# A change to a kernel

A Trainium2 kernel in raw Bass. Each change is traced through the code before it is run; then its result is given, and at the end why.

## The inputs

From the reference program:

~~~python
kernel_name = 'mk_adaln_ffn_d1_seqx_r4_560e10'
~~~

The reference program's inputs, by name, type and shape:

~~~text
x: float32 [16, 256, 256]
condB_zX: float32 [16]
condB_zY: float32 [16]
condB_zR: float32 [16]
L0_ffn_ln1_w: float32 [256]
L0_ffn_ln1_b: float32 [256]
L0_ffn_in_proj_w: float32 [768, 256]
L0_ffn_in_proj_b: float32 [768]
L0_ffn_out_proj_w: float32 [256, 256]
L0_ffn_out_proj_b: float32 [256]
L0_ffn_ln2_w: float32 [256]
L0_ffn_ln2_b: float32 [256]
L0_ffn_router_w: float32 [8, 256]
L0_ffn_w1: float32 [8, 256, 512]
L0_ffn_w2: float32 [8, 512, 256]
~~~

## The kernel

This version passes the check below. Parts that the changes do not touch are left out, as marked.

~~~python
from contextlib import ExitStack
import concourse.bass as bass
from concourse import mybir
P = 128
F32 = mybir.dt.float32
F32R = mybir.dt.float32r
BF16 = mybir.dt.bfloat16
I32 = mybir.dt.int32
U32 = mybir.dt.uint32
ALU = mybir.AluOpType
ACT = mybir.ActivationFunctionType
AX = mybir.AxisListType.X
EPS = 1e-5
def adaln_moe_block(nc, x, zX, zY, zR, ln1_w, ln1_b, in_w, in_b, out_w, out_b, ln2_w, ln2_b,
                    router_w, w1, w2, out):
    S, B, H = x.shape
    NH, D = 16, H // 16
    E, _, F = w1.shape
    HC, FC = H // P, F // P
    G = B // P * S
    FEW = 4
    ORDER = [(c, p) for a, b in ((0, FEW), (FEW, S)) for c in range(B // P) for p in range(a, b)]
    AGAIN = S + FEW
    KV = S + 2 * FEW
    ENDS = (5, 9, 13, 18, 23, 27, G)
    GROUPS = [range(a, b) for a, b in zip((0,) + ENDS, ENDS)]
    NG = len(GROUPS)
    GMAX = max(len(r) for r in GROUPS)
    FIRST = [0] + [2 * e - (E - 1) for e in ENDS[:-1]] + [2 * G + E - 1]
    ALL = FIRST[NG]
    TMAX = max(b - a for a, b in zip(FIRST, FIRST[1:]))
    CAP = G * P + 2 * P
    ROW = H + 1 + E
    RING = 10
    NX = 6
    NY = 4
    SCALE = float(D) ** -0.5
    DU = 8
    AHEAD = 4
    TP = 4
    NPV = 3
    ctx = ExitStack()
    with ctx:
        def sb(name, shape, dt=F32):
            return ctx.enter_context(nc.sbuf_tensor(name, shape, dt))
        def psum(name):
            return ctx.enter_context(nc.psum_tensor(name, [P, 512], F32))
        def sem(name):
            return ctx.enter_context(nc.semaphore(name))
        def pair(name):
            return [sem(f"{name}{i}") for i in range(2)]
        xs_d = nc.dram_tensor("xs_d", [E * (CAP + P), ROW], F32).ap()
# ... lines 53 to 101 left out
        odd = sb("odd", [P, GMAX * E])
        sums = sb("sums", [P, (GMAX + 1) * E])
        slot_row = sb("slot_row", [P, 2, G], U32)
        pre_row = sb("pre_row", [P, E], U32)
        tab = sb("tab", [P, ALL], I32)
        iota_i = tab[:, 0:TMAX + 3 * E + 1]
        tabr = sb("tabr", [P, ALL], I32)
        tabw_1 = sb("tabw_1", [P, 2 * (ALL // 2 + 1)], I32)
        tabw = tabw_1[:, 1:ALL + 1]
        passed = sb("passed", [P, 44])
        apart = tt[:, 1, 0:(TMAX + E - 1) // E, :].rearrange("p a b -> p (a b)").bitcast(I32)
        live = sb("live", [P, TMAX])
        xin = sb("xin", [P, NX, ROW])
        zrow = xp[:, :, :].rearrange("p i h -> p (i h)")[:, 0:ROW]
        y = sb("y", [P, NY, H])
        xT = sb("xT", [P, HC * P])
        hm_hmT = sb("hm_hmT", [P, 2 * F])
        hm, hmT = hm_hmT[:, 0:F], hm_hmT[:, F:2 * F]
        b_tr, b_qk, b_v, b_at, b_x, b_h, b_t, b_y = [psum(n) for n in
            ("b_tr", "b_qk", "b_v", "b_at", "b_x", "b_h", "b_t", "b_y")]
        names = """const_ready params_in z_in win_in bias_in wT_ready wT_sb wr_sb bias_split bias_lo_in alpha_ready
            w1_in w2_in
            sums_ready scaled du_ready stats1 stats2 rstd1 rstd2 xhat1 xhat2 hT_ready hT_sb h2T_ready h2T_sb
            qkv_ready qk_sb v_sb sc_ready exp_ready pv_piece pv_used aT_sb o_ready x1_ready lg_ready lg_sb
            rt_sub rt_exp rt_m rt_cum rt_cum_sb slots_ready tab_ready pre_ready
            x_tr xT_sb h_ready gelu_done hT2_ready hmT_sb y_ready y_sb pre_done
            dve_chain pool_chain""".split()
        s = {n: sem(n) for n in names}
        x_in, y_added = pair("x_in"), pair("y_added")
        x1_added = [sem(f"x1_added{i}") for i in range(4)]
        xin_in = [sem(f"xin_in{i}") for i in range(NX)]
        scattered = [sem(f"scattered{i}") for i in range(NG)]
        NCOPY = 4
        copied = [sem(f"copied{i}") for i in range(NCOPY)]
        wraw = kv[:, 0:8, :]
        wrraw = kv[0:E, 16, :]
        braw = kv[0:1, 17:21, :]
        blo = pv_prod[0:1, 0, :].bitcast(F32R)
        NPIECE = [p // TP + 1 for c, p in ORDER]
        PIECES = [sum(NPIECE[:g]) for g in range(G + 1)]
        NPLACES = 2 + S // TP
        ROUTE = {GROUPS[r][-1] + 4: r for r in range(NG - 1)}
        PER = 2
        SCATTER = {}
        for g, r in ROUTE.items():
            for i, step in enumerate(GROUPS[r]):
                SCATTER[g + 2 + i // PER, i % PER] = step
        PREFIX = (G - AHEAD - 1, G - AHEAD, G - 2, G - 1)
        PLACES = {0: (), 1: (0,), 2: (0, 1), 3: (0, 1, 2), 4: (0, 0, 1, 2)}
        WANT = [0] * 13 + [2] * 7 + [1] * 2 + [2] * 10 + [1] * 3
        def group_of(j):
            return [r for r in range(NG) if j >= FIRST[r]][-1]
        def scattered_by(r):
            return max([g for (g, n), step in SCATTER.items() if step == GROUPS[r][-1]] + [G + 3 if r == NG - 1 else 0])
        SLOTS = {(g, n): [] for g in range(-AHEAD, G + 3) for n in range(NPLACES)}
        at = -1
        for g in range(G + 3):
            for n in PLACES[WANT[g]]:
                if scattered_by(group_of(max(at + 3, 0))) < g:
                    SLOTS[g, n].append(at)
                    at += 1
        LEFT = range(at, ALL)
        TAIL = FIRST[NG - 1]
        def projected_late(g):
            return g > AGAIN
        W1_FROM = 1
        W2_FROM = 3
        def runs(g0, n):
            out, g = [], g0
            while g < g0 + n:
                k = min(g0 + n - g, RING - g % RING)
                out.append((g, g % RING, k))
                g += k
            return out
        def done_in(g):
            return [j for n in range(NPLACES) for j in SLOTS.get((g, n), ()) if j >= 1]
        def added_to(j):
            return y_added[j % 2], 16 * (j // 2 + 1)
        def half_of(g):
            return ORDER[g]
        def keys_at(g, t):
            c, _ = ORDER[g]
            return S + t if c and t < 2 * FEW else t
        def values_at(g, t):
            return KV + keys_at(g, t)
        block = ctx.enter_context(nc.Block())
        @block.sync
        def _(sp):
            def col(a):
                return a.rearrange("(k p) -> p k", p=P)
            for i, a in enumerate((zX, zY, zR)):
                sp.dma_start(z[:, i, :], a.rearrange("(o n) -> o n", o=1).to_broadcast([P, S])).then_inc(s["z_in"], 16)
            def load(g):
                c, p = half_of(g)
                i = g % 2
                if g >= 2:
                    sp.wait_ge(s["du_ready"], g - 1)
                sp.dma_start(xp[:, i, 1:H + 1], x[p, c * P:(c + 1) * P, :]).then_inc(x_in[i], 16)
                up, dn = xud[:, i, 0, :], xud[:, i, 1, :]
                first = up[0:1, :], x[p, 1:2, :]
                last = dn[P - 1:P, :], x[p, B - 2:B - 1, :]
                if c == 0:
                    sp.dma_start(first[0], first[1]).then_inc(x_in[i], 16)
                    sp.dma_start(up[1:P - 1, :], x[p, 0:P - 2, :]).then_inc(x_in[i], 16)
                    sp.dma_start(up[P - 1:P, :], x[p, P - 2:P - 1, :]).then_inc(x_in[i], 16)
                    sp.dma_start(dn, x[p, 1:P + 1, :]).then_inc(x_in[i], 16)
                else:
                    sp.dma_start(up, x[p, c * P - 1:(c + 1) * P - 1, :]).then_inc(x_in[i], 16)
                    sp.dma_start(dn[0:P - 2, :], x[p, c * P + 1:(c + 1) * P - 1, :]).then_inc(x_in[i], 16)
                    sp.dma_start(dn[P - 2:P - 1, :], x[p, (c + 1) * P - 1:(c + 1) * P, :]).then_inc(x_in[i], 16)
                    sp.dma_start(last[0], last[1]).then_inc(x_in[i], 16)
            load(0)
            sp.dma_start(braw[:, 0:3, :], in_b.rearrange("(o t h) -> o t h", o=1, h=H)).then_inc(s["bias_in"], 16)
            sp.dma_start(braw[:, 3:4, :], out_b.rearrange("(o t h) -> o t h", o=1, h=H)).then_inc(s["bias_in"], 16)
            sp.dma_start(wraw[:, 0:6, :], in_w.rearrange("(t p) h -> p t h", p=P)).then_inc(s["win_in"], 16)
            sp.dma_start(wraw[:, 6:8, :], out_w.rearrange("(t p) h -> p t h", p=P)).then_inc(s["win_in"], 16)
            sp.dma_start(wrraw, router_w).then_inc(s["win_in"], 16)
            load(1)
            for i, a in enumerate((ln1_w, ln1_b, ln2_w, ln2_b)):
                sp.dma_start(ln[:, i, :], col(a), allow_slow_non_contiguous=True).then_inc(s["params_in"], 16)
            sp.wait_ge(s["bias_split"], 2)
            sp.dma_start(bias[1:2, :].bitcast(F32), blo.bitcast(F32)).then_inc(s["bias_lo_in"], 16)
            def copy_x(i):
                n = S * B // NCOPY
                sp.dma_start(out_rows[i * n:(i + 1) * n, :],
                             x.rearrange("s b h -> (s b) h")[i * n:(i + 1) * n, :]).then_inc(copied[i], 16)
            def tile_in(j):
                if j in FIRST:
                    r = group_of(j)
                    sp.wait_ge(s["tab_ready"], r + 1)
                    sp.wait_ge(scattered[r], 32 * len(GROUPS[r]))
                if j == TAIL:
                    sp.wait_ge(s["pre_done"], 16 * E)
                if j >= NX:
                    sp.wait_ge(*added_to(j - NX))
                row = sp.value_load(tabr[0:1, j:j + 1], min_val=0, max_val=E * CAP - P)
                sp.dma_start(xin[:, j % NX, :], xs_d[bass.ds(row, P), :]).then_inc(xin_in[j % NX], 16)
            def slot(j):
                if j == -1:
                    tile_in(0)
                    tile_in(1)
                if j + 3 < ALL:
                    tile_in(j + 3)
            def place(g, n):
                for j in SLOTS[g, n]:
                    slot(j)
            for g in range(-AHEAD, G + 3):
                if 2 <= g + AHEAD + 1 < G:
                    load(g + AHEAD + 1)
                if 0 <= g - W1_FROM < E:
                    e = g - W1_FROM
                    sp.dma_start(w1_s[:, e * HC * F:(e + 1) * HC * F].rearrange("p (k f) -> p k f", k=HC),
                                 w1[e].rearrange("(k p) f -> p k f", p=P)).then_inc(s["w1_in"], 16)
                if 0 <= g - W2_FROM < E:
                    e = g - W2_FROM
                    sp.dma_start(w2_s[:, e * FC * H:(e + 1) * FC * H].rearrange("p (k h) -> p k h", k=FC),
                                 w2[e].rearrange("(k p) h -> p k h", p=P)).then_inc(s["w2_in"], 16)
                if g % 2 and 0 <= (g + 1) // 2 < NCOPY:
                    copy_x((g + 1) // 2)
                for n in range(NPLACES):
                    place(g, n)
            for j in LEFT:
                slot(j)
            for i in range(NCOPY):
                sp.wait_ge(copied[i], 16)
            for i in range(4):
                sp.wait_ge(x1_added[i], 16 * (G // 4))
            for j in (ALL - 2, ALL - 1):
                sp.wait_ge(*added_to(j))
        @block.gpsimd
        def _(pool):
            links = [0]
            def link(ins):
                links[0] += 1
                ins.then_inc(s["pool_chain"], 1)
                pool.wait_ge(s["pool_chain"], links[0])
            link(pool.memset(power[:, :], -0.5))
            link(pool.memset(ident[:, :], 0.0))
            pool.affine_select(out=ident[:, :], in_=ident[:, :], compare_op=ALU.not_equal, fill=1.0, base=0,
                               pattern=[[-1, P]], channel_multiplier=1).then_inc(s["const_ready"], 1)
            pool.wait_ge(s["z_in"], 16 * 3)
            link(pool.tensor_tensor(alpha[:, 0, :], z[:, 0, :], z[:, 1, :], ALU.add))
            link(pool.tensor_scalar(alpha[:, 0, :], alpha[:, 0, :], -2.0, None, ALU.mult))
            link(pool.tensor_tensor(alpha[:, 0, :], alpha[:, 0, :], z[:, 2, :], ALU.add))
            pool.tensor_scalar(alpha[:, 1, :], z[:, 2, :], -1.0, None, ALU.mult).then_inc(s["alpha_ready"], 1)
            def later_constants():
                link(pool.memset(ones_b[:, :], 1.0))
                pool.affine_select(out=lower[:, :], in_=ones_b[:, :], compare_op=ALU.is_gt, fill=0.0, base=0,
                                   pattern=[[1, P]], channel_multiplier=-1).then_inc(s["const_ready"], 1)
                pool.memset(ones_r[:, :].bitcast(F32), 1.0).then_inc(s["const_ready"], 1)
                links_of = [pool.iota(iota_i[:, 0:TMAX], [[1, TMAX]], base=0, channel_multiplier=0),
                            pool.iota(iota_i[:, TMAX:TMAX + E], [[CAP, E]], base=P, channel_multiplier=0),
                            pool.iota(iota_i[:, TMAX + E:TMAX + 2 * E], [[CAP, E]], base=P - 1, channel_multiplier=-1),
                            pool.iota(iota_i[:, TMAX + 2 * E:TMAX + 3 * E], [[P, E]], base=E * CAP, channel_multiplier=1),
                            pool.iota(iota_i[:, TMAX + 3 * E:TMAX + 3 * E + 1], [[1, 1]], base=0, channel_multiplier=1),
                            *[pool.iota(idt[:, g:g + n], [[B, n]], base=p * B + c * P, channel_multiplier=1)
                              for g, c, p, n in ((0, 0, 0, FEW), (FEW, 1, 0, FEW), (2 * FEW, 0, FEW, S - FEW), (AGAIN, 1, FEW, S - FEW))]]
                links_of.append(pool.iota(tabw_1[:, :].rearrange("p (a b) -> p a b", b=2), [[16, ALL // 2 + 1], [0, 2]],
                                          base=0, channel_multiplier=0))
                link(links_of[-1])
                pool.tensor_copy(iota_f[:, :], iota_i[:, :]).then_inc(s["const_ready"], 1)
            def neighbours(g):
                i = g % 2
                pool.wait_ge(x_in[i], 80 * (g // 2 + 1))
                link(pool.tensor_copy(xp[:, i, 0:H + 2:H + 1], xp[:, i, 2:H:H - 3]))
                link(pool.tensor_tensor(xud[:, i, 0, :], xud[:, i, 0, :], xud[:, i, 1, :], ALU.add))
                pool.tensor_tensor(xud[:, i, 1, :], xp[:, i, 0:H], xp[:, i, 2:H + 2], ALU.add).then_inc(s["sums_ready"], 1)
            def diffuse(g):
                i = g % 2
                d = du[:, g % DU, :]
                pool.wait_ge(s["scaled"], 3 * (g + 1))
                link(pool.tensor_tensor(d, d, xp[:, i, 1:H + 1], ALU.mult))
                link(pool.tensor_tensor(d, d, xud[:, i, 0, :], ALU.add))
                pool.tensor_tensor(d, d, xud[:, i, 1, :], ALU.add).then_inc(s["du_ready"], 1)
            def deviation(g, k):
                pool.wait_ge(s[("stats1", "stats2")[k]], g + 1)
                i = g % 2
                link(pool.tensor_scalar(rstd[:, k, i:i + 1], mv[:, k, i, 1:2], EPS, None, ALU.add))
                pool.tensor_tensor(rstd[:, k, i:i + 1], rstd[:, k, i:i + 1], power[:, :], ALU.pow).then_inc(s[("rstd1", "rstd2")[k]], 1)
            def scatter(g):
                r = [r for r in range(NG) if g in GROUPS[r]][0]
                if g == GROUPS[r][0]:
                    pool.wait_ge(s["slots_ready"], r + 1)
                for k in range(2):
                    pool.indirect_dma_start(xs_d, bass.IndirectOffsetOnAxis(ap=slot_row[:, k, g:g + 1], axis=0),
                                            ring[:, g % RING, :], None).then_inc(scattered[r], 16)
            def prefix(i):
                if i == 0:
                    link(pool.memset(zrow, 0.0))
                    link(pool.tensor_copy(zrow[:, H:H + 1].bitcast(I32), idt[:, 0:1]))
                    pool.wait_ge(s["pre_ready"], 1)
                for e in (2 * i, 2 * i + 1):
                    pool.indirect_dma_start(xs_d, bass.IndirectOffsetOnAxis(ap=pre_row[:, e:e + 1], axis=0),
                                            zrow, None).then_inc(s["pre_done"], 16)
            def add_x1(g):
                c, p = half_of(g)
                pool.wait_ge(s["x1_ready"], g + 1)
                if c == 0 and p % (S // NCOPY) == 0:
                    pool.wait_ge(copied[p // (S // NCOPY)], 16)
                pool.dma_start(out[p, c * P:(c + 1) * P, :], x1[:, g % 4, :], accum_op=ALU.add).then_inc(x1_added[g % 4], 16)
            def add_y(j):
                pool.wait_ge(s["y_sb"], j + 1)
                if j in FIRST:
                    for i in range(4):
                        pool.wait_ge(x1_added[i], 16 * len([g for g in range(ENDS[group_of(j)]) if g % 4 == i]))
                if j >= LEFT[0]:
                    behind = pool.value_load(tabw[0:1, j:j + 1], min_val=16, max_val=16 * ALL)
                    pool.wait_ge(y_added[(j - 1) % 2], behind)
                    pool.tensor_tensor(passed[:, j - LEFT[0]:j - LEFT[0] + 1], power[:, :], power[:, :], ALU.add)
                elif j >= 1:
                    pool.wait_ge(*added_to(j - 1))
                if j >= 2:
                    pool.wait_ge(*added_to(j - 2))
                pool.indirect_dma_start(out_rows, bass.IndirectOffsetOnAxis(ap=xin[:, j % NX, H:H + 1].bitcast(U32), axis=0),
                                        y[:, j % NY, :], None, compute_op=ALU.add).then_inc(y_added[j % 2], 16)
            def scatter_at(g, n):
                if (g, n) in SCATTER:
                    scatter(SCATTER[g, n])
            neighbours(0)
            for g in range(-AHEAD, G + 3):
                adds = [j - 1 for j in done_in(g - 1)]
                for j in adds[:1]:
                    add_y(j)
                scatter_at(g, 0)
                if g == -AHEAD:
                    diffuse(0)
                    later_constants()
                if g < 0 <= g + 3:
                    deviation(g + 3, 0)
                if g + AHEAD + 1 < G:
                    neighbours(g + AHEAD + 1)
                if 0 <= g < G - 3:
                    deviation(g + 3, 0)
                if 0 <= g - 2 < G:
                    deviation(g - 2, 1)
                    add_x1(g - 2)
                if g + AHEAD + 1 < G:
                    diffuse(g + AHEAD + 1)
                for j in adds[1:]:
                    add_y(j)
                if g in PREFIX:
                    prefix(PREFIX.index(g))
                scatter_at(g, 1)
            left = [j - 1 for j in done_in(G + 2)] + list(range(LEFT[0] - 1, ALL))
            while left[0] < LEFT[1]:
                add_y(left.pop(0))
            for g in GROUPS[NG - 1]:
                scatter(g)
                add_y(left.pop(0))
            for j in left:
                add_y(j)
        @block.scalar
        def _(act):
            def flat(t):
                return t[:, :, :].rearrange("p k b -> p (k b)")
            def scale(g):
                i, (_, p) = g % 2, half_of(g)
                if g == 0:
                    act.wait_ge(s["alpha_ready"], 1)
                if g >= DU:
                    act.wait_ge(s["x1_ready"], g - DU + 1)
                act.wait_ge(x_in[i], 80 * (g // 2 + 1))
                act.activation(du[:, g % DU, :], xp[:, i, 1:H + 1], ACT.Identity, bias=alpha[:, 0, p:p + 1],
                               scale=alpha[:, 1, p:p + 1]).then_inc(s["scaled"], 1)
                act.wait_ge(s["sums_ready"], g + 1)
                act.activation(xud[:, i, 0, :], xud[:, i, 0, :], ACT.Copy, scale=z[:, 1, p:p + 1]).then_inc(s["scaled"], 1)
                act.activation(xud[:, i, 1, :], xud[:, i, 1, :], ACT.Copy, scale=z[:, 0, p:p + 1]).then_inc(s["scaled"], 1)
            def affine(dst, bank, k):
                for c in range(HC):
                    ins = act.activation(dst[:, c * P:(c + 1) * P], bank[:, c * P:(c + 1) * P], ACT.Identity,
                                         scale=ln[:, 2 * k, c:c + 1], bias=ln[:, 2 * k + 1, c:c + 1])
                return ins
            def setup():
                act.wait_ge(s["bias_in"], 32)
                act.activation(bias[0:1, :], braw.rearrange("o a h -> o (a h)"), ACT.Copy).then_inc(s["bias_split"], 1)
                for k in range(HC):
                    qk_bank, vo_bank = ((b_x, b_h), (b_t, b_y))[k]
                    act.wait_ge(s["wT_ready"], 2 * k + 1)
                    act.activation(wqkv[:, k, 0:2 * H], qk_bank[:, :], ACT.Copy).then_inc(s["wT_sb"], 1)
                    act.wait_ge(s["wT_ready"], 2 * k + 2)
                    act.activation(wqkv[:, k, 2 * H:3 * H], vo_bank[:, 0:H], ACT.Copy).then_inc(s["wT_sb"], 1)
                    act.activation(wo[:, k, :], vo_bank[:, H:2 * H], ACT.Copy).then_inc(s["wT_sb"], 1)
                act.wait_ge(s["wT_ready"], 5)
                act.activation(wr[:, :], b_at[:, 0:HC * E], ACT.Copy).then_inc(s["wr_sb"], 1)
            def turned_in(j):
                act.wait_ge(s["x_tr"], j + 1)
                affine(xT, b_x, 1).then_inc(s["xT_sb"], 1)
            def gelu(j):
                act.wait_ge(s["h_ready"], j + 1)
                act.activation(hm[:, :], b_h[:, :], ACT.Gelu).then_inc(s["gelu_done"], 1)
            def turned_h(j):
                act.wait_ge(s["hT2_ready"], j + 1)
                act.activation(hmT[:, :], b_t[:, :], ACT.Copy).then_inc(s["hmT_sb"], 1)
            def result(j):
                if j in FIRST:
                    act.wait_ge(s["tab_ready"], group_of(j) + 1)
                e = act.value_load(tab[0:1, j:j + 1], min_val=0, max_val=E - 1)
                act.wait_ge(s["y_ready"], j + 1)
                if j >= NY:
                    act.wait_ge(*added_to(j - NY))
                act.activation(y[:, j % NY, :], b_y[:, 0:H], ACT.Copy,
                               scale=xin[:, j % NX, bass.ds(e + (H + 1), 1)]).then_inc(s["y_sb"], 1)
            def slot(j):
                if j == -1:
                    turned_in(0)
                else:
                    turned_h(j)
                if 0 <= j - 1 < TAIL:
                    result(j - 1)
                if j + 1 < ALL:
                    gelu(j + 1)
                if j + 2 < ALL:
                    turned_in(j + 2)
            def place(g, n):
                for j in SLOTS[g, n]:
                    slot(j)
            def exponentials(g):
                n = NH * (half_of(g)[1] + 1)
                act.wait_ge(s["sc_ready"], g + 1)
                act.activation(pr[:, 0:n], sc[:, g % 2, 0:n], ACT.Exp, scale=SCALE).then_inc(s["exp_ready"], 1)
            def queries_keys(g):
                p = half_of(g)[1]
                act.wait_ge(s["qkv_ready"], g + 1)
                act.activation(q[:, g % 2, :], b_qk[:, 0:H], ACT.Copy).then_inc(s["qk_sb"], 1)
                act.activation(kv[:, keys_at(g, p), :], b_qk[:, H:2 * H], ACT.Copy).then_inc(s["qk_sb"], 1)
            def values(g):
                act.activation(kv[:, values_at(g, half_of(g)[1]), :], b_v[:, 0:H], ACT.Copy).then_inc(s["v_sb"], 1)
            def odds(r):
                n = len(GROUPS[r])
                act.wait_ge(s["rt_sub"], r + 1)
                act.activation(odd[:, 0:n * E], odd[:, 0:n * E], ACT.Exp).then_inc(s["rt_exp"], 1)
            act.wait_ge(s["alpha_ready"], 1)
            act.activation(junk[:, 1:2], alpha[:, 0, 0:1], ACT.Copy)
            for g in range(-AHEAD, G + 3):
                if 0 <= g - 2 < G:
                    act.wait_ge(s["pv_used"], PIECES[g - 1])
                    if g - 2 >= 1:
                        act.wait_ge(s["o_ready"], g - 2)
                    act.activation(flat(aT), b_at[:, 0:H], ACT.Copy).then_inc(s["aT_sb"], 1)
                if g - 3 >= 0:
                    act.wait_ge(s["h2T_ready"], g - 2)
                    if g - 3 >= 1:
                        act.wait_ge(s["lg_ready"], g - 3)
                    affine(flat(h2T), b_tr, 1).then_inc(s["h2T_sb"], 1)
                if g == -AHEAD:
                    scale(0)
                    setup()
                if 0 <= g - 1 < G:
                    exponentials(g - 1)
                if g - 1 in ROUTE:
                    odds(ROUTE[g - 1])
                if g >= 0 and SLOTS[g, 0] and g < G:
                    act.activation(junk[:, 0:1], junk[:, 1:2], ACT.Gelu)
                if 0 <= g + 1 < G:
                    queries_keys(g + 1)
                    values(g + 1)
                place(g, 0)
                if 0 <= g + 2 < G:
                    act.wait_ge(s["hT_ready"], g + 3)
                    if g == -2:
                        act.wait_ge(s["params_in"], 16 * 4)
                    if g + 2 >= 1:
                        act.wait_ge(s["qkv_ready"], g + 2)
                    affine(flat(hT), b_tr, 0).then_inc(s["hT_sb"], 1)
                if g + AHEAD + 1 < G:
                    scale(g + AHEAD + 1)
                place(g, 1)
                if g - 3 >= 0:
                    act.wait_ge(s["lg_ready"], g - 2)
                    act.activation(logits[:, g - 3, :], b_tr[:, H:H + E], ACT.Copy).then_inc(s["lg_sb"], 1)
                for n in range(2, NPLACES):
                    place(g, n)
            slot(LEFT[0])
            odds(NG - 1)
            for j in LEFT[1:]:
                slot(j)
        @block.vector
        def _(dve):
            count = [0]
            def tick(ins):
                count[0] += 1
                ins.then_inc(s["dve_chain"], 1)
                return count[0]
            def need(n):
                dve.wait_ge(s["dve_chain"], n)
            def link(ins):
                need(tick(ins))
            def spread(col, n, m):
                return col.rearrange("p (n o) -> p n o", o=1).to_broadcast([P, n, m])
            dve.wait_ge(s["bias_split"], 1)
            dve.tensor_tensor(blo, braw.rearrange("o a h -> o (a h)"), bias[0:1, :].bitcast(F32),
                              ALU.subtract).then_inc(s["bias_split"], 1)
            def unit(src, g, k):
                dve.wait_ge(s[("rstd1", "rstd2")[k]], g + 1)
                if k == 0 and g >= 2:
                    dve.wait_ge(s["hT_ready"], g - 1)
                if k == 1 and g >= RING:
                    r = [r for r in range(NG) if g - RING in GROUPS[r]][0]
                    dve.wait_ge(scattered[r], 32 * len(GROUPS[r]))
                dst = hn[:, g % 2, :] if k == 0 else ring[:, g % RING, 0:H]
                dve.tensor_scalar(dst, src, mv[:, k, g % 2, 0:1], rstd[:, k, g % 2:g % 2 + 1], ALU.subtract,
                                  ALU.mult).then_inc(s[("xhat1", "xhat2")[k]], 1)
            def result(j):
                if j in FIRST:
                    dve.wait_ge(s["tab_ready"], group_of(j) + 1)
                e = dve.value_load(tab[0:1, j:j + 1], min_val=0, max_val=E - 1)
                dve.wait_ge(s["y_ready"], j + 1)
                dve.wait_ge(*added_to(j - NY))
                dve.tensor_scalar(y[:, j % NY, :], b_y[:, 0:H], xin[:, j % NX, bass.ds(e + (H + 1), 1)],
                                  live[:, j - TAIL:j - TAIL + 1], ALU.mult, ALU.mult).then_inc(s["y_sb"], 1)
            def top(g):
                dve.wait_ge(s["lg_sb"], g + 1)
                n = tick(dve.max(top8[:, g, :], logits[:, g, :]))
                return n, g
            def top_index(n_g):
                n, g = n_g
                need(n)
                return tick(dve.max_index(idx8[:, g, :], top8[:, g, :], logits[:, g, :]))
            def route_a(r, last):
                g0, n = GROUPS[r][0], len(GROUPS[r])
                ohv = oh[:, :, 0:n * E].rearrange("p k (g e) -> p k g e", e=E)
                need(last)
                link(dve.tensor_copy(idxf[:, :, 0:n].rearrange("p k g -> p g k"), idx8[:, g0:g0 + n, 0:2]))
                io = iota_t[:, 0:E].rearrange("p (o e) -> p o e", o=1).to_broadcast([P, n, E])
                for k in range(2):
                    last = dve.tensor_tensor(ohv[:, k], io, idxf[:, k, 0:n].rearrange("p (g o) -> p g o", o=1).to_broadcast([P, n, E]),
                                             ALU.is_equal)
                link(last)
                dve.tensor_tensor(chosen[:, 0:n * E], oh[:, 0, 0:n * E], oh[:, 1, 0:n * E], ALU.add).then_inc(s["rt_m"], 1)
                dve.tensor_tensor(odd[:, 0:n * E].rearrange("p (g e) -> p g e", e=E), logits[:, g0:g0 + n, :],
                                  top8[:, g0:g0 + n, 0:1].to_broadcast([P, n, E]), ALU.subtract).then_inc(s["rt_sub"], 1)
            base, done, acc, top_of, s8, l8 = [rs[:, 16 * i:16 * i + E + 1] for i in range(6)]
            cnt, full, d8, col = [rs[:, 96 + 8 * i:104 + 8 * i] for i in range(4)]
            def counted(r):
                n = len(GROUPS[r])
                dve.wait_ge(s["rt_cum"], r + 1)
                dve.tensor_copy(sums[:, 0:(n + 1) * E], b_at[:, 0:(n + 1) * E]).then_inc(s["rt_cum_sb"], 1)
            def counts_from_zero():
                dve.memset(done[:, 0:E], 0.0)
                dve.memset(acc[:, :], 0.0)
                dve.memset(top_of[:, :], 1.0)
                link(dve.tensor_copy(base[:, 0:E], ebase))
            def weigh(r):
                g0, n = GROUPS[r][0], len(GROUPS[r])
                A = odd[:, 0:n * E].rearrange("p (g e) -> p g e", e=E)
                dve.wait_ge(s["rt_exp"], r + 1)
                link(dve.tensor_reduce(col[:, 0:n], A, AX, ALU.add))
                link(dve.reciprocal(col[:, 0:n], col[:, 0:n]))
                link(dve.tensor_tensor(A, A, spread(col[:, 0:n], n, E), ALU.mult))
                for g, i, k in runs(g0, n):
                    last = dve.tensor_tensor(ring[:, i:i + k, H + 1:ROW], A[:, g - g0:g - g0 + k, :],
                                             chosen[:, (g - g0) * E:(g - g0 + k) * E].rearrange("p (g e) -> p g e", e=E), ALU.mult)
                    last = dve.tensor_copy(ring[:, i:i + k, H:H + 1].bitcast(I32), idt[:, g:g + k].rearrange("p (g o) -> p g o", o=1))
                return tick(last)
            def route_b(r):
                g0, n = GROUPS[r][0], len(GROUPS[r])
                ohv = oh[:, :, 0:n * E].rearrange("p k (g e) -> p k g e", e=E)
                cum = sums[:, 0:n * E].rearrange("p (g e) -> p g e", e=E)
                tot = sums[:, n * E:(n + 1) * E]
                sv = tt[:, 0, 0:n, :]
                meta = weigh(r)
                dve.wait_ge(s["rt_cum_sb"], r + 1)
                link(dve.tensor_tensor(sv, cum, base[:, 0:E].rearrange("p (o e) -> p o e", o=1).to_broadcast([P, n, E]), ALU.add))
                if r == 0:
                    pre = tick(dve.tensor_tensor(d8, cum[:, 0, :], kpre, ALU.add))
                for k in range(2):
                    last = tick(dve.tensor_tensor(ohv[:, k], ohv[:, k], sv, ALU.mult))
                need(last)
                link(dve.tensor_reduce(idxf[:, :, 0:n], ohv, AX, ALU.add))
                need(meta)
                dve.tensor_copy(slot_row[:, :, g0:g0 + n], idxf[:, :, 0:n]).then_inc(s["slots_ready"], 1)
                link(dve.tensor_tensor(base[:, 0:E], base[:, 0:E], tot, ALU.add))
                if r == 0:
                    need(pre)
                    link(dve.tensor_tensor(full, dump, d8, ALU.subtract))
                    link(dve.tensor_tensor(full, full, chosen[:, 0:E], ALU.mult))
                    dve.tensor_tensor(pre_row[:, :], full, d8, ALU.add).then_inc(s["pre_ready"], 1)
                link(dve.tensor_tensor(cnt, base[:, 0:E], ebase, ALU.subtract))
                m, final = FIRST[r + 1] - FIRST[r], r == NG - 1
                link(dve.tensor_scalar(smalli[:, :], cnt, float(P - 1 if final else 0), None, ALU.add))
                link(dve.tensor_scalar(smalli[:, :], smalli[:, :], 7, None, ALU.arith_shift_right))
                link(dve.tensor_copy(full, smalli[:, :]))
                link(dve.tensor_tensor(full, full, done[:, 0:E], ALU.subtract))
                link(dve.tensor_tensor_scan(d8, top_of[:, 0:E], full, 0.0, ALU.mult, ALU.add))
                link(dve.tensor_scalar(acc[:, 1:E + 1], d8, float(m), None, ALU.min))
                link(dve.tensor_tensor(full, done[:, 0:E], acc[:, 0:E], ALU.subtract))
                dve.tensor_tensor(done[:, 0:E], full, acc[:, 1:E + 1], ALU.add)
                made = tick(dve.tensor_tensor(tt[:, 0, 0:m, 0:E - 1], spread(iota_t[:, 0:m], m, E - 1),
                                              acc[:, 1:E].rearrange("p (o e) -> p o e", o=1).to_broadcast([P, m, E - 1]), ALU.is_ge))
                last = tick(dve.scalar_tensor_tensor(out=s8[:, 0:E], in0=full, scalar=float(P), in1=ebase, op0=ALU.mult, op1=ALU.add))
                need(made)
                te = tick(dve.tensor_reduce(tf[:, 0, 0:m], tt[:, 0, 0:m, 0:E - 1], AX, ALU.add))
                need(last)
                link(dve.tensor_tensor(d8[:, 0:E - 1], s8[:, 1:E], s8[:, 0:E - 1], ALU.subtract))
                link(dve.tensor_tensor(tt[:, 1, 0:m, 0:E - 1], tt[:, 0, 0:m, 0:E - 1],
                                       d8[:, 0:E - 1].rearrange("p (o e) -> p o e", o=1).to_broadcast([P, m, E - 1]), ALU.mult))
                link(dve.tensor_reduce(tf[:, 1, 0:m], tt[:, 1, 0:m, 0:E - 1], AX, ALU.add))
                link(dve.scalar_tensor_tensor(out=tf[:, 1, 0:m], in0=iota_t[:, 0:m], scalar=float(P), in1=tf[:, 1, 0:m],
                                              op0=ALU.mult, op1=ALU.add))
                row = tabr[:, FIRST[r]:FIRST[r + 1]]
                if not final:
                    rows_made = tick(dve.tensor_scalar(row, tf[:, 1, 0:m], s8[:, 0:1], None, ALU.add))
                else:
                    link(dve.tensor_scalar(tf[:, 1, 0:m], tf[:, 1, 0:m], s8[:, 0:1], None, ALU.add))
                    link(dve.tensor_scalar(l8[:, 0:E], base[:, 0:E], float(P), None, ALU.subtract))
                    link(dve.tensor_tensor(d8[:, 0:E - 1], l8[:, 1:E], l8[:, 0:E - 1], ALU.subtract))
                    link(dve.tensor_tensor(tt[:, 1, 0:m, 0:E - 1], tt[:, 0, 0:m, 0:E - 1],
                                           d8[:, 0:E - 1].rearrange("p (o e) -> p o e", o=1).to_broadcast([P, m, E - 1]), ALU.mult))
                    link(dve.tensor_reduce(tf[:, 2, 0:m], tt[:, 1, 0:m, 0:E - 1], AX, ALU.add))
                    link(dve.tensor_scalar(tf[:, 2, 0:m], tf[:, 2, 0:m], l8[:, 0:1], None, ALU.add))
                    link(dve.tensor_tensor(tf[:, 2, 0:m], tf[:, 2, 0:m], tf[:, 1, 0:m], ALU.min))
                    rows_made = tick(dve.tensor_copy(row, tf[:, 2, 0:m]))
                    link(dve.tensor_tensor(tf[:, 1, 0:m], tf[:, 1, 0:m], tf[:, 2, 0:m], ALU.subtract))
                    dve.tensor_scalar(live[:, 0:m], tf[:, 1, 0:m], iota_p, None, ALU.is_le)
                need(te)
                if r == 0:
                    need(rows_made)
                    dve.tensor_copy(tab[:, 0:m], tf[:, 0, 0:m]).then_inc(s["tab_ready"], 1)
                else:
                    a, b = FIRST[r], FIRST[r + 1]
                    dve.tensor_copy(tab[:, a:b], tf[:, 0, 0:m])
# ... lines 663 to 668 left out
            for g in range(-AHEAD, G + 3):
                T = ORDER[g][1] + 1 if 0 <= g < G else 0
                def stats():
                    dve.wait_ge(s["du_ready"], g + 4)
                    if g + 3 >= 1:
                        dve.wait_ge(s["stats1"], g + 3)
                    return tick(dve.bn_stats(small[:, 48:54], du[:, (g + 3) % DU, :]))
                def aggregate(st):
                    need(st)
                    if g + 3 >= 2:
                        dve.wait_ge(s["xhat1"], g + 2)
                    dve.bn_aggr(mv[:, 0, (g + 3) % 2, :], small[:, 48:54]).then_inc(s["stats1"], 1)
# ... lines 681 to 690 left out
                    def multiply(m):
                        t0, t1 = m * TP, min(T, m * TP + TP)
                        if m >= 2:
                            need(summed[m - 2])
                        made.append(tick(dve.tensor_tensor(
                            qk_prod[:, m % 2, 0:(t1 - t0) * H].rearrange("p (t h) -> p t h", h=H),
                            q[:, g % 2, :].rearrange("p (o h) -> p o h", o=1).to_broadcast([P, t1 - t0, H]),
                            kv[:, keys_at(g, t0):keys_at(g, t0) + t1 - t0, :], ALU.mult)))
                    def add_up(m):
                        t0, t1 = m * TP, min(T, m * TP + TP)
                        need(made[m])
                        summed.append(tick(dve.tensor_reduce(
                            scv.rearrange("p n t -> p t n")[:, t0:t1, :],
                            qk_prod[:, m % 2, 0:(t1 - t0) * H].rearrange("p (t n d) -> p t n d", n=NH, d=D), AX, ALU.add)))
# ... lines 705 to 719 left out
                if g - 1 in ROUTE:
                    counted(ROUTE[g - 1])
                first = stats() if 0 <= g + 3 < G else None
                st = None
                if 0 <= g - 2 < G:
# ... lines 725 to 729 left out
                T = ORDER[v][1] + 1 if 0 <= v < G else 0
                if 0 <= v < G:
# ... lines 732 to 741 left out
                    total = tick(dve.reciprocal(small[:, 32:32 + NH], small[:, 16:16 + NH]))
                    ordered = top(g - 4) if 0 <= g - 4 else None
                    need(total)
                    total = tick(dve.tensor_tensor(prv, prv, spread(small[:, 32:32 + NH], NH, T), ALU.mult))
# ... lines 746 to 749 left out
                    def value_products(m):
                        t0, t1 = m * TP, min(T, m * TP + TP)
                        at = PIECES[v] + m
                        if at >= NPV:
                            dve.wait_ge(s["pv_used"], at - NPV + 1)
                        dve.tensor_tensor(pv_prod[:, at % NPV, 0:(t1 - t0) * H].rearrange("p (t n d) -> p t n d", n=NH, d=D),
                                                kv[:, values_at(v, t0):values_at(v, t0) + t1 - t0, :].rearrange("p t (n d) -> p t n d", d=D),
                                                pr[:, 0:NH * T].rearrange("p (n t o) -> p t n o", t=T, o=1)[:, t0:t1, :, :].to_broadcast([P, t1 - t0, NH, D]),
                                          ALU.mult).then_inc(s["pv_piece"], 1)
                    for m in range(NPIECE[v]):
                        value_products(m)
                if st:
                    need(st)
                    dve.wait_ge(s["xhat2"], g - 3)
                    dve.bn_aggr(mv[:, 1, g % 2, :], small[:, 54:60]).then_inc(s["stats2"], 1)
                for step in ([g - 4, g - 3] if g == G + 1 else [g - 3] if g > G + 1 else []):
                    last = top_index(top(step))
                if g in ROUTE:
# ... lines 768 to 779 left out
        def _(pe):
# ... lines 781 to 790 left out
            def turn_in(j, i, loads):
                pe.wait_ge(xin_in[i], loads * 16)
                if j >= 1:
                    pe.wait_ge(s["xT_sb"], j)
                for k in range(HC):
                    mm = pe.transpose(b_x[:, k * P:(k + 1) * P], xin[:, i, k * P:(k + 1) * P], ident[:, :])
                mm.then_inc(s["x_tr"], 1)
            def expert(j):
                return pe.value_load(tab[0:1, j:j + 1], min_val=0, max_val=E - 1)
            def up(j, e):
                pe.wait_ge(s["xT_sb"], j + 1)
                for k in range(HC):
                    mm = pe.matmul(b_h[:, :], xT[:, k * P:(k + 1) * P], w1_s[:, bass.ds(e * (HC * F) + k * F, F)],
                                   start=(k == 0), stop=(k == HC - 1))
                mm.then_inc(s["h_ready"], 1)
            def turn_h(j):
                pe.wait_ge(s["gelu_done"], j + 1)
                for k in range(FC):
                    mm = pe.transpose(b_t[:, k * P:(k + 1) * P], hm[:, k * P:(k + 1) * P], ident[:, :])
                mm.then_inc(s["hT2_ready"], 1)
            def down(j, e):
                pe.wait_ge(s["hmT_sb"], j + 1)
                if j >= 1:
                    pe.wait_ge(s["y_sb"], j)
                for k in range(FC):
                    mm = pe.matmul(b_y[:, 0:H], hmT[:, k * P:(k + 1) * P], w2_s[:, bass.ds(e * (FC * H) + k * H, H)],
                                   start=(k == 0), stop=(k == FC - 1))
                mm.then_inc(s["y_ready"], 1)
            def next_expert(j):
                if j in FIRST:
                    pe.wait_ge(s["tab_ready"], group_of(j) + 1)
                return expert(j)
            loaded = {}
            def slot(j):
                if j == -1:
                    pe.wait_ge(s["w1_in"], 16 * E)
                    pe.wait_ge(s["w2_in"], 16 * E)
                    turn_in(0, 0, 1)
                if j >= 0 and j not in loaded:
                    loaded[j] = expert(j)
                if j + 1 < ALL:
                    e_next = loaded[j + 1] = next_expert(j + 1)
                if j >= 0:
                    turn_h(j)
                if j + 1 < ALL:
                    up(j + 1, e_next)
                if j + 2 < ALL:
                    turn_in(j + 2, (j + 2) % NX, (j + 2) // NX + 1)
                if j >= 0:
                    down(j, loaded.pop(j))
            def router(g):
                pe.wait_ge(s["h2T_sb"], g + 1)
                if g + 5 < G:
                    pe.wait_ge(s["hT_sb"], g + 6)
                for k in range(HC):
                    mm = pe.matmul(b_tr[:, H:H + E], h2T[:, k, :], wr[:, k * E:(k + 1) * E], start=(k == 0), stop=(k == HC - 1))
                mm.then_inc(s["lg_ready"], 1)
            def place(g, n):
                for j in SLOTS[g, n]:
                    slot(j)
            def count_tokens(r):
                n = len(GROUPS[r])
                pe.wait_ge(s["rt_m"], r + 1)
                pe.matmul(b_at[:, 0:n * E], lower[:, :], chosen[:, 0:n * E], start=True, stop=False, skip_group_check=True)
                for i in range(1, n):
                    pe.matmul(b_at[:, i * E:n * E], ones_b[:, :], chosen[:, 0:(n - i) * E], start=False, stop=False,
                              skip_group_check=True)
                for i in range(n):
                    mm = pe.matmul(b_at[:, n * E:(n + 1) * E], ones_b[:, :], chosen[:, i * E:(i + 1) * E], start=False,
                                   stop=(i == n - 1), skip_group_check=True)
                mm.then_inc(s["rt_cum"], 1)
# ... lines 862 to 879 left out
            def project(g, biased):
                pe.wait_ge(s["aT_sb"], g + 1)
                if not biased:
                    if g + 1 in ROUTE:
                        count_tokens(ROUTE[g + 1])
                    pe.matmul(b_at[:, H:2 * H], ones_r[:, :], bias[:, 3 * H:4 * H], start=True, stop=False)
                for k in range(HC):
                    mm = pe.matmul(b_at[:, H:2 * H], aT[:, k, :], wo[:, k, :], start=False, stop=(k == HC - 1))
                mm.then_inc(s["o_ready"], 1)
            def queries_keys_values(g):
                pe.wait_ge(s["hT_sb"], g + 1)
                for bank, a, b in ((b_qk, 0, 2 * H), (b_v, 2 * H, 3 * H)):
                    for k in range(HC):
                        mm = pe.matmul(bank[:, 0:b - a], hT[:, k, :], wqkv[:, k, a:b], start=False, stop=(k == HC - 1))
                mm.then_inc(s["qkv_ready"], 1)
            for g in range(-2, G + 3):
                if g - 3 >= 0:
                    pe.wait_ge(s["xhat2"], g - 2)
                    if g - 3 >= 1:
                        pe.wait_ge(s["lg_sb"], g - 3)
                    else:
                        pe.wait_ge(s["hT_sb"], g + 2)
                    for k in range(HC):
# ... lines 903 to 924 left out
                if 0 <= v < G:
                    T = half_of(v)[1] + 1
# ... lines 927 to 950 left out
_INS = ["x", "condB_zX", "condB_zY", "condB_zR", "L0_ffn_ln1_w", "L0_ffn_ln1_b", "L0_ffn_in_proj_w",
        "L0_ffn_in_proj_b", "L0_ffn_out_proj_w", "L0_ffn_out_proj_b", "L0_ffn_ln2_w", "L0_ffn_ln2_b",
        "L0_ffn_router_w", "L0_ffn_w1", "L0_ffn_w2"]
def kernel(**inputs):
# ... lines 955 to 959 left out
    for name in _INS:
        a = np.ascontiguousarray(inputs[name])
        arrays[f"in_{name}_dram"] = a
        args.append(nc.dram_tensor(f"in_{name}_dram", a.shape, mybir.dt.from_np(a.dtype), kind="ExternalInput").ap())
    out = nc.dram_tensor("out_dram", inputs["x"].shape, F32, kind="ExternalOutput").ap()
# ... lines 965 to 968 left out
~~~

## The check

Each version is built for the chip and then run in the instruction-level simulator with its race detector on. The run must end, and the outputs must be finite and agree with the reference within bounds. A version can fail by a data race, a semaphore race, a deadlock, NaN or inf, wrong values, a read of memory that it has not written, or a refusal by the build. The simulator fills memory that was never written with NaN and refuses most reads of bytes that still belong to an earlier tile.

## Change 1, to the kernel above

~~~diff
--- before.py
+++ after.py
@@ -246,8 +246,8 @@
                 for j in SLOTS[g, n]:
                     slot(j)
             for g in range(-AHEAD, G + 3):
-                if 2 <= g + AHEAD + 1 < G:
-                    load(g + AHEAD + 1)
+                if 2 <= g + AHEAD + 2 < G:
+                    load(g + AHEAD + 2)
                 if 0 <= g - W1_FROM < E:
                     e = g - W1_FROM
                     sp.dma_start(w1_s[:, e * HC * F:(e + 1) * HC * F].rearrange("p (k f) -> p k f", k=HC),
@@ -358,18 +358,19 @@
                 if (g, n) in SCATTER:
                     scatter(SCATTER[g, n])
             neighbours(0)
-            for g in range(-AHEAD, G + 3):
+            diffuse(0)
+            neighbours(1)
+            deviation(0, 0)
+            diffuse(1)
+            neighbours(2)
+            later_constants()
+            for g in range(-AHEAD + 1, G + 3):
                 adds = [j - 1 for j in done_in(g - 1)]
                 for j in adds[:1]:
                     add_y(j)
                 scatter_at(g, 0)
-                if g == -AHEAD:
-                    diffuse(0)
-                    later_constants()
-                if g < 0 <= g + 3:
-                    deviation(g + 3, 0)
-                if g + AHEAD + 1 < G:
-                    neighbours(g + AHEAD + 1)
+                if g < -1:
+                    deviation(g + 4, 0)
                 if 0 <= g < G - 3:
                     deviation(g + 3, 0)
                 if 0 <= g - 2 < G:
@@ -377,6 +378,8 @@
                     add_x1(g - 2)
                 if g + AHEAD + 1 < G:
                     diffuse(g + AHEAD + 1)
+                if g + AHEAD + 2 < G:
+                    neighbours(g + AHEAD + 2)
                 for j in adds[1:]:
                     add_y(j)
                 if g in PREFIX:
@@ -421,6 +424,8 @@
                     act.wait_ge(s["wT_ready"], 2 * k + 2)
                     act.activation(wqkv[:, k, 2 * H:3 * H], vo_bank[:, 0:H], ACT.Copy).then_inc(s["wT_sb"], 1)
                     act.activation(wo[:, k, :], vo_bank[:, H:2 * H], ACT.Copy).then_inc(s["wT_sb"], 1)
+                    if k == 0:
+                        scale(1)
                 act.wait_ge(s["wT_ready"], 5)
                 act.activation(wr[:, :], b_at[:, 0:HC * E], ACT.Copy).then_inc(s["wr_sb"], 1)
             def turned_in(j):
@@ -503,8 +508,8 @@
                     if g + 2 >= 1:
                         act.wait_ge(s["qkv_ready"], g + 2)
                     affine(flat(hT), b_tr, 0).then_inc(s["hT_sb"], 1)
-                if g + AHEAD + 1 < G:
-                    scale(g + AHEAD + 1)
+                for i in ([g + 4] if g in (-2, -1) else [4, 5] if g == 0 else [g + AHEAD + 1] if 0 < g < G - AHEAD - 1 else []):
+                    scale(i)
                 place(g, 1)
                 if g - 3 >= 0:
                     act.wait_ge(s["lg_ready"], g - 2)
~~~

### Trace

1. Hunks, in order.
 - sp loop: `load(g + AHEAD + 1)` becomes `load(g + AHEAD + 2)`; touches xp, xud, x_in, and the wait on du_ready.
 - pool prologue: neighbours(0), diffuse(0), neighbours(1), deviation(0, 0), diffuse(1), neighbours(2), later_constants() are straight-line; the loop starts at -3; touches sums_ready, du_ready, rstd1, const_ready, pool_chain.
 - pool loop: `if g < -1: deviation(g + 4, 0)` replaces the old early branch; the old neighbours call goes.
 - pool loop: neighbours(g+6) is placed after diffuse(g+5).
 - act setup: scale(1) after the k == 0 copies; touches du slot 1, xud slot 1, scaled.
 - act loop: scale indices come from a list.

2. Coverage of each index. Taking AHEAD = 4:
 - Loads: load(0) and load(1) come before the loop; g = -4 gives load(2), g = -3 load(3), up to g = G-7 giving load(G-1). Each is made once.
 - neighbours: 0, 1, 2 in the prologue; g = -3 gives 3, up to g = G-7 giving G-1.
 - diffuse: 0, 1, then g = -3 gives 2, up to g = G-6 giving G-1.
 - deviation(.,0): 0 in the prologue; g = -3 gives 1; g = -2 gives 2; g = -1 gives none; g = 0 gives 3; up to g = G-4 giving G-1.
 - scale: 0 just before setup and 1 in it; g = -4 and -3 give an empty list; g = -2 gives 2, g = -1 gives 3, g = 0 gives 4 and 5, g = 1 gives 6, and g = G-6 gives G-1.
 All sequences are complete and ascending, so thresholds such as `3 * (g + 1)` on scaled and `g + 1` on sums_ready still name the right increment.

3. Does load(k) overwrite slot k % 2 too early? It waits `du_ready, g - 1`, that is k-1, so diffuse(k-2) has completed. That diffuse waited for all three scaled increments of scale(k-2), and its links order its own reads. xp and xud of the slot are therefore free. For load(2) the threshold is 1, diffuse(0); for load(6) at sp g = 0 it is 5, diffuse(4). The x_in count also stays exact: 80 more arrive only after diffuse(k-2), which follows the waits on the earlier 80. This closes on the unchanged wait inside load.

4. Neighbours ahead of the next diffuse: neighbours(k+1) writes the other slot from diffuse(k), and follows load(k+1), which follows diffuse(k-1). No overlap. For an unlinked last instruction, diffuse(k)'s final add touches du and xud of slot k % 2, while neighbours(k+1) touches slot (k+1) % 2.

5. Start-up, as a possible cycle.
 - act: alpha_ready precedes everything; scale(0) needs sums_ready 1 from neighbours(0), which is first on pool after the constants.
 - pool diffuse(0) needs scaled 3: met. neighbours(1) needs load(1), which has no du_ready wait and sits before sp's bias_split wait.
 - act setup copies k = 0 after wT_ready 1 and 2 from the PE; scale(1) then needs x_in[1] and sums_ready 2: met. It frees act for wT_ready 3.
 - deviation(0, 0) needs stats1 at 1. DVE at g = -3 runs stats with `du_ready, g + 4` = 1: met by diffuse(0).
 - diffuse(1) needs scaled 6, from scale(1).
 - neighbours(2) needs load(2): sp passes `bias_split, 2` (act then DVE's first instruction) and du_ready 1.
 Then later_constants runs.

6. Can something needed before later_constants wait on a later const_ready value? The PE's weight turning needs `ident`, which carries const_ready 1, issued before. The DVE instructions visible before stats(0) wait only for bias_split. counts_from_zero reads `ebase`, but its call is in left-out code, as are biases and the PE setup. Those lines cannot be judged; no printed line makes stats(0) or wT_ready 2 depend on const_ready above 1. This is the residual risk. The const_ready increments keep their order.

7. Pool g = -3: deviation(1, 0) needs stats1 at 2; DVE at g = -2 needs du_ready 2, already given. diffuse(2) needs scaled 9; act reaches scale(2) at g = -2 after hT_ready 1, which depends on rstd1 1: given. neighbours(3) needs load(3), du_ready 2: given.

8. Pool g = -2: deviation(2, 0) needs stats1 at 3, DVE g = -1, du_ready 3 from diffuse(2), and `xhat1, g + 2` = 1. diffuse(3) needs scale(3), in act g = -1, behind queries_keys(0) and hT_ready 2, hence rstd1 2: given at g = -3. neighbours(4) needs load(4), du_ready 3: given.

9. Pool g = -1: diffuse(4) needs scale(4), now in act g = 0, later than before. Act gets there after queries_keys(1) and hT_ready 3, hence rstd1 3, given by deviation(2, 0) at pool g = -2. scale(4) needs sums_ready 5, given. Then neighbours(5) follows load(5), du_ready 4.
 scale(5), immediately after scale(4) on act, needs sums_ready 6, which follows diffuse(4), which needs only scale(4). Act stalls but does not block itself.
 Pool g = 0: deviation(3, 0) needs stats1 4 from DVE g = 0, with du_ready 4 given; diffuse(5) has scaled 18.

10. Middle trip. Pool g: diffuse(g+5) needs scale(g+5) in act g, whose sums_ready g+6 came from neighbours(g+5) at pool g-1. neighbours(g+6) needs sp to start iteration g, with du_ready g+5 from pool g-1.
 Could sp be stuck in place(g-1) on a y_added that pool issues only in adds[1:] after neighbours(g+6)? If the slots of g-1 are j0 and j0+1, tile_in(j+3) waits for added_to(j-3), at most j0-2. Slot j0-1 lies in iteration g-2 or an earlier one, so by the end of iteration g-1 pool has issued add_y(j0-2). No cycle. The scattered wait is covered by `scattered_by(...) < g`: those scatters lie in pool iterations up to g-2 for sp's g-1.

11. Act: place(g, 0) stands before scale. Its turned_in(j+2) needs the tile loaded in sp's slot j-1, in an iteration before g, since WANT never exceeds 2 and place 0 then holds one slot. sp's iteration g-1 opens with du_ready g+4, from pool g-2. No circle.

12. Reuse elsewhere. du: scale(k) still waits `x1_ready, g - DU + 1`. rstd and mv: aggregate waits xhat1, so deviation(k) comes after unit(k-2). zrow aliases xp: prefix(0) runs at pool G-5, after diffuse(G-1) at G-6; the reads of xp by scale precede that diffuse, and diffuse's own xp read is linked.

13. Operands: no new shape or buffer appears, and every call uses an existing function, so legality and space are unchanged.

14. Weighing: the riskiest new point is the prologue's deviation(0, 0) and diffuse(1) before later_constants, closed on printed lines by stats needing only du_ready 1 and scale(1) needing only wT_ready 2. The riskiest overwrite, the earlier load, is closed by `sp.wait_ge(s["du_ready"], g - 1)`. No fault was met; a pass is forecast, with a deadlock through an unseen const_ready wait as the remaining chance.

Verdict before the run: it passes the check (chance of passing: 84 in 100).

### Result

The version passed the check. It also gave the right result on a Trainium2 chip.

## Why change 1 passed

A near version deadlocked:

~~~text
DeadlockException: Deadlock detected!
simulate(): machine quiescent with 11 timeline(s) still parked — deadlock:
  Core 0: SP waits for PL, PL waits for SP.
  Core 0: SP is stuck at I-348 (TensorLoad, kernel.py:237): y_added0 (Sem159) is 16 and must be >= 32. PL I-1962 (DMACopy, kernel.py:355) would add 16, but comes 5 instructions after I-1952, where PL is stuck; 34 more instructions would add to it.
  Core 0: PL is stuck at I-1952 (TensorCopy, kernel.py:306): x_in0 (Sem157) is 960 and must be >= 1040. SP I-362 (DMACopy, kernel.py:199) would add 16, but comes 5 instructions after I-348, where SP is stuck; 19 more instructions would add to it.
[cut]
~~~

From that version to this one:

~~~diff
--- before.py
+++ after.py
@@ -247,6 +247,6 @@
                     slot(j)
             for g in range(-AHEAD, G + 3):
-                if 2 <= g + AHEAD + 1 < G:
-                    load(g + AHEAD + 1)
+                if 2 <= g + AHEAD + 2 < G:
+                    load(g + AHEAD + 2)
                 if 0 <= g - W1_FROM < E:
                     e = g - W1_FROM
~~~

The easiest place to break was the new pairing in pool iteration g: `neighbours(g + AHEAD + 2)` now sits ahead of `for j in adds[1:]`. It is held by `load(g + AHEAD + 2)` at the top of sp's iteration g, before `place(g, n)`.

The near version kept `load(g + AHEAD + 1)`. Its PL waits for x_in0 at 1040 = 80 · 13, which is `neighbours(24)` in pool iteration 18. There `load(24)` belonged to sp iteration 19. SP is stuck with y_added0 at 16, needing 32: `added_to(2)`, from `tile_in(8)` in `slot(5)`. Taking E = 8, as the four two-expert `prefix` calls imply, SLOTS puts slots 4 and 5 at g = 18 and 2 and 3 at g = 17. So pool iteration 18 has adds [1, 2], and `add_y(2)` stands behind `neighbours(24)`. Each side waits for the other.

With the changed line, `load(24)` precedes `slot(5)`, needs only du_ready 23 (`diffuse(22)`, pool iteration 17), and the circle is gone. The rule comes from the code, confirmed by the message: an in-order queue must issue a load before any wait that its consumer's queue satisfies only after consuming that load.

The trace in hindsight. The forecast was right. Step 10 decided it: sp's iteration g-1 needs only `add_y(j0-2)` from pool g-1. For g = 19 that is `add_y(2)` from pool 18, exactly the increment missing in the near version.

Step 11 is false for the first slot: "loaded in sp's slot j-1, in an iteration before g". For j = -1, sp's `slot(-1)` itself calls `tile_in(0)` and `tile_in(1)`, in the same iteration, g = 13. No cycle follows: `load(19)` at its top needs du_ready 18, from pool iteration 12.

Step 6 left a doubt over unseen const_ready waits, and step 5's wT_ready order rested on left-out PE lines; the pass settles both.

To carry over. When one queue's consumer of a load moves a step earlier, check that the load still precedes, on its own queue, every wait whose increment the consumer's queue issues only after that consumer. Run one trip with real indices.
